# A change to a kernel

A Trainium2 kernel in raw Bass for eight cores. Each change is traced through the code before it is run; then its result is given, and at the end why.

## The inputs

From the reference program:

~~~python
kernel_name = 'mk_flamingo_gated_d1_seqx_r8_4e82dc'
~~~

The reference program's inputs, by name, type and shape, before any split over the cores:

~~~text
x: float32 [128, 64, 128]
ctx_1024: float32 [128, 64, 128]
mask_BxS2_bf1: bool [128, 64]
g_xattn: float32 [1]
g_ffn: float32 [1]
L0_xattn_gm: float32 [128]
L0_xattn_bm: float32 [128]
L0_xattn_gl: float32 [128]
L0_xattn_bl: float32 [128]
L0_xattn_Wq: float32 [128, 1024]
L0_xattn_Wk: float32 [128, 1024]
L0_xattn_Wv: float32 [128, 1024]
L0_xattn_Wo: float32 [1024, 128]
L0_ffn_U1: float32 [128, 32]
L0_ffn_V1: float32 [32, 512]
L0_ffn_b1: float32 [512]
L0_ffn_U2: float32 [512, 32]
L0_ffn_V2: float32 [32, 128]
L0_ffn_b2: float32 [128]
~~~

## The kernel

This version passes the check below. Parts that the changes do not touch are left out, as marked.

~~~python
from contextlib import ExitStack
import numpy as np
import concourse.bass as bass
from concourse import mybir
F32 = mybir.dt.float32
F32R = mybir.dt.float32r
BF16 = mybir.dt.bfloat16
U8 = mybir.dt.uint8
ALU = mybir.AluOpType
ACT = mybir.ActivationFunctionType
AX_X = mybir.AxisListType.X
NCORES = 8
P = 128
EPS = 1e-5
MASKED = 3.0e38
WARMING = 10
THIRDS = 3
GM, BM, GL, BL, G_XATTN, G_FFN, B1 = 0, 1, 2, 3, 4, 5, 6
GAMMA, BETA, B2 = 0, 1, 2
def flamingo_gated_block(
    nc: bass.Bass,
    kv_in: bass.AP,
# ... lines 23 to 35 left out
):
    NB, D = kv_in.shape[1:]
    F = mask.shape[0] // NB
    Q = P - F
    KV = F + Q
    NC = wqT.shape[1]
    H = 2 * NC
    DH = P // 2
    R3, DFF = v1.shape
    FC, RANK = u2.shape[1:]
    GB = 4
    NG = NB // GB
    GT = GB * Q
    TG = GT // P
    HB = NC // 2
    W2 = H * Q // 2
    SCALE = float(DH) ** -0.5
    N_COLS, N_ROWS = cols.shape[1], rows.shape[1]
    assert D == P and Q == DH and W2 == 512 and 2 * GT == 512 and FC == 4 and NG == 4 and TG == 2
    assert R3 == THIRDS * RANK and FC * RANK == P
    def wait(eng, sem, count):
        if count > 0:
            eng.wait_ge(sem, count)
    with ExitStack() as stack:
        def sb(name, shape, dt=F32):
            return stack.enter_context(nc.sbuf_tensor(name, shape, dt))
        def sem(name):
            return stack.enter_context(nc.semaphore(name))
        w_qk = sb("w_qk", [P, 2, NC, D])
        w_vo = sb("w_vo", [P, 2, NC, D])
        raw = sb("raw", [P, NB, D])
        x1 = sb("x1", [P, NB // 2, D])
        kv = sb("kv", [P, 2, GB, D])
        kv_hi = sb("kv_hi", [P, 2, GB, D], F32R)
        kv_lo = sb("kv_lo", [P, 2, GB, D], F32R)
        kvT = sb("kvT", [P, 2, GB, KV])
        latT_hi = sb("latT_hi", [P, 2, GB, Q], F32R)
        latT_lo = sb("latT_lo", [P, 2, GB, Q], F32R)
# ... lines 74 to 76 left out
        b_lo = sb("b_lo", [P, H, D], F32R)
        tT = sb("tT", [P, 2, GB, H, Q])
        probs = sb("probs", [P, 2, NC, KV])
        pt_hi = sb("pt_hi", [P, H * Q], F32R)
        pt_lo = sb("pt_lo", [P, H * Q], F32R)
        u_hi = sb("u_hi", [P, 2, H, GB, Q], F32R)
        u_lo = sb("u_lo", [P, 2, H, GB, Q], F32R)
        yT = sb("yT", [P, GT])
# ... lines 85 to 90 left out
        ident = sb("ident", [P, P])
# ... lines 92 to 100 left out
        kv_st = sb("kv_st", [P, 2, GB, 6])
        kv_mv = sb("kv_mv", [P, 2, GB, 2])
# ... lines 103 to 113 left out
        gelu = w_qk[:, :, :, :].rearrange("p a (c t) d -> p a c (t d)", c=FC)
        xhat = w_vo[:, 0, :, :]
        x1_b2 = w_vo[:, 1, :, :]
        fin = raw[:, 0:NB // 2, :]
        ones = tT[:, 1, 0, 0:4, :].rearrange("p h q -> p (h q)").bitcast(BF16)
        xT_hi = a_lo[:, 0:2 * TG, :].rearrange("p (e t) d -> p e (t d)", e=2)
        xT_lo = a_lo[:, 2 * TG:4 * TG, :].rearrange("p (e t) d -> p e (t d)", e=2)
        r_stack = a_lo[0:R3, 4 * TG:6 * TG, :].rearrange("p (e t) d -> p e (t d)", e=2)
        b_sum = (raw[:, NB // 2:NB // 2 + 4, :], raw[:, NB // 2 + 4:NB // 2 + 8, :], kv[:, 1, :, :], kvT[:, 0, :, :])
        u_last = tT[:, 0, :, :, :].rearrange("p b h q -> p (b h q)").rearrange("p (h b q) -> p h b q", h=H, b=GB)
        s_sb = kv[:, 0, :, :].rearrange("p (e t) d -> p e (t d)", e=2)
        r_mid, r_end = slice(RANK, 2 * RANK), slice(2 * RANK, R3)
        def of_unit(tile, n):
            m = n // 2
            return tile[:, :, :].rearrange("p (c e) d -> p e c d", e=2)[:, n % 2, 4 * m:4 * m + 4, :]
        def tiles_of(i):
            first = TG * i if i < NG - 1 else TG * (NG - 1) + i - (NG - 1)
            return range(first, first + (TG if i < NG - 1 else 1))
        def in_pair(i):
            first = tiles_of(i)[0] % TG
            return min(i, NG - 1) % 2, slice(first, first + len(tiles_of(i)))
        def by_head(bank):
            return bank[:, :].rearrange("p (c d) -> p c d", d=D)
        bank = [stack.enter_context(nc.psum_tensor(f"bank{n}", [P, 512], F32)) for n in range(8)]
        sc_bank, tr_bank, u_bank, t_bank, y_bank = bank[0:2], bank[2:4], bank[4:6], bank[6], bank[7]
        FOLD_A = bank[0:4]
        T0_BANKS = [bank[n] for n in (4, 5, 6, 7)]
        KVT_BANKS = [t_bank, tr_bank[0], y_bank, t_bank]
        FOLD_B = [bank[n] for n in (4, 5, 7, 7)]
        XT_BANKS = [t_bank, t_bank, t_bank, y_bank, y_bank]
        YN_BANKS = [t_bank, t_bank, y_bank]
        Y_LAST = bank[0:2]
        H_BANKS = [(bank[n], bank[n + 1]) for n in (2, 2, 2, 0)]
        s_bank = bank[4]
        O_BANKS = [bank[n] for n in (5, 5, 5, 5, 6)]
        raw_in = [sem(f"raw_in{n}") for n in range(3)]
# ... lines 150 to 165 left out
        ln_var = sem("ln_var")
        ln_rstd = sem("ln_rstd")
        z_done = sem("z_done")
        kv_scaled = sem("kv_scaled")
        kv_done = sem("kv_done")
        kv_hi_done = sem("kv_hi_done")
        kv_lo_done = sem("kv_lo_done")
        kvT_done = sem("kvT_done")
        kvT_out = sem("kvT_out")
        latT_hi_done = sem("latT_hi_done")
# ... lines 176 to 190 left out
        exp_done = sem("exp_done")
        rsum_done = sem("rsum_done")
        probs_done = sem("probs_done")
        pT_done = sem("pT_done")
        pT_hi_done = sem("pT_hi_done")
        pT_lo_done = sem("pT_lo_done")
        u_done = sem("u_done")
        u_hi_done = sem("u_hi_done")
        u_lo_done = sem("u_lo_done")
# ... lines 200 to 227 left out
        RAW_OF = (0, 1, 2, 2)
        block = stack.enter_context(nc.Block())
        @block.sync
        def _(sp):
            sp.dma_start(raw[:, 0:GB, :], kv_in[:, 0:GB, :]).then_inc(raw_in[0], 16)
            for n in range(2):
                pairs = slice(NC // 2 * n, NC // 2 * (n + 1))
                sp.dma_start(w_qk[:, 1, pairs, :], wkT[:, pairs, :]).then_inc(wqk_in[n], 16)
            for n in range(2):
                sp.wait_ge(wqk_in[n], 32)
            sp.dma_start(mask_u8[:, :, :].rearrange("p b f -> p (b f)"),
                         mask.partition_broadcast(P)).then_inc(mask_in, 16)
            sp.dma_start(raw[:, GB:2 * GB, :], kv_in[:, GB:2 * GB, :]).then_inc(raw_in[1], 16)
            for i, w in enumerate((wvT, wo)):
                sp.dma_start(w_vo[:, i, :, :], w).then_inc(wvo_in, 16)
            sp.dma_start(row[:, :, :], rows).then_inc(rows_in, 16)
            sp.dma_start(raw[:, 2 * GB:NB, :], kv_in[:, 2 * GB:NB, :]).then_inc(raw_in[2], 16)
            sp.dma_start(x1[:, :, :], x_in).then_inc(x_in_done, 16)
            sp.wait_ge(fold_a, 4)
            for dst, src in ((u1_sb[:, :], u1), (v1_sb, v1), (u2_sb[:, :, :], u2), (v2_sb[:, :], v2)):
                sp.dma_start(dst, src).then_inc(ffn_w_in, 16)
            for i in range(NG + 1):
                tiles = slice(tiles_of(i)[0], tiles_of(i)[-1] + 1)
                sp.wait_ge(fin_done, i + 1)
                sp.dma_start(out[:, tiles, :], fin[:, tiles, :]).then_inc(stored, 16)
            sp.wait_ge(stored, 16 * (NG + 1))
        @block.tensor
        def _(pe):
# ... lines 256 to 263 left out
            def kv_transposes(g):
                pe.wait_ge(z_done, g + 1)
                if g == 1:
                    pe.wait_ge(a_lo_done, 3)
                elif g == 2:
                    pe.wait_ge(b_lo_done, 4)
                elif g == 3:
                    pe.wait_ge(t_out, NC * (g - 1))
                for b in range(GB):
                    mm = pe.transpose(KVT_BANKS[g][:, b * P:(b + 1) * P], kv[:, g % 2, b, :], ident[:, :])
                mm.then_inc(kvT_done, 1)
            def t_pair(dst, g, p):
                for n in range(2):
                    h = 2 * p + n
                    mm = split3(dst[:, n * GT:(n + 1) * GT], a_hi[:, h, :], a_lo[:, h, :],
                                latT_hi[:, g % 2, :, :].rearrange("p b q -> p (b q)"),
                                latT_lo[:, g % 2, :, :].rearrange("p b q -> p (b q)"))
                return mm
# ... lines 282 to 306 left out
            def t_beside(g, p):
                if p == 0:
                    pe.wait_ge(latT_lo_done, g + 1)
                    if g == 1:
                        pe.wait_ge(t0_out_act, NC // 2)
                    elif g == 2:
                        pe.wait_ge(t_out, NC)
                    else:
                        pe.wait_ge(kvT_out, 2 * g + 2)
                else:
                    pe.wait_ge(t_out, NC * (g - 1) + p)
                    if p == NC - 2:
                        wait(pe, x1_done, g - 2)
                t_pair(t_bank, g, p).then_inc(t_done, 1)
            def u_half(s, h):
                e, b = s // GB % 2, s % GB
                if b == 0 and h == 0:
                    pe.wait_ge(kv_lo_done, s // GB + 1)
                pe.wait_ge(pT_lo_done, 2 * s + h + 1)
                if s == 0:
                    pe.wait_ge(b_lo_done, h + 1)
                wait(pe, u_lo_done if s <= NB - GB else u_hi_done, 2 * (s - 1) + h + 1)
                half = slice(h * W2, (h + 1) * W2)
                split3(u_bank[h][:, :], kv_hi[:, e, b, :], kv_lo[:, e, b, :], pt_hi[:, half],
                       pt_lo[:, half]).then_inc(u_done, 1)
            def p_transposes(s, h):
                pe.wait_ge(probs_done, 2 * s + h + 1)
                for n in range(HB):
                    mm = pe.transpose(tr_bank[h][:, n * P:(n + 1) * P], probs[:, s % 2, HB * h + n, :], ident[:, :])
                mm.then_inc(pT_done, 1)
# ... lines 337 to 350 left out
            def y_transposes(g):
                pe.wait_ge(yT_out, g + 1)
                if g == 0:
                    pe.wait_ge(t_out, NC * (g + 2) + 6)
                elif g == 1:
                    pe.wait_ge(xT_lo_done, 1)
                for t in range(TG):
                    mm = pe.transpose(YN_BANKS[g][:, t * P:(t + 1) * P], yT[:, t * P:(t + 1) * P], ident[:, :])
                mm.then_inc(y_nat, 1)
# ... lines 360 to 389 left out
            def h_half(g, n):
                if n == 0:
                    pe.wait_ge(r_lo_done, g + 1)
                if g == 0:
                    pe.wait_ge(pT_lo_done, 2 * NB - 1 + n)
                elif g == 3:
                    pe.wait_ge(x1_done, NG + n)
                else:
                    pe.wait_ge(gelu_done, FC * (g - 1) + 2 * (n + 1))
# ... lines 399 to 463 left out
            for s in range(1, GB + 2):
                g, k = s // GB, s % GB
                scores(s, 0)
                t_beside(g + 1, 2 * k)
                if s >= 2:
                    u_half(s - 2, 0)
                scores(s, 1)
                p_transposes(s - 1, 0)
                t_beside(g + 1, 2 * k + 1)
                if s >= 2:
                    u_half(s - 2, 1)
                if s == GB - 1:
                    kv_transposes(2)
                p_transposes(s - 1, 1)
                if s <= 2:
                    b_fold(s + 1)
            for s in range(GB + 2, NB - GB):
                g, k = s // GB, s % GB
                scores(s, 0)
                t_beside(g + 1, 2 * k)
                u_half(s - 2, 0)
                scores(s, 1)
                p_transposes(s - 1, 0)
                t_beside(g + 1, 2 * k + 1)
                u_half(s - 2, 1)
                p_transposes(s - 1, 1)
                if s == 2 * GB + 2:
                    y_transposes(0)
                if s == 2 * GB - 1:
                    kv_transposes(3)
                y_quarter(s // GB - 1 - (k < 2), (k - 2) % 4)
            for s in range(NB - GB, NB):
                k = s % GB
                scores(s, 0)
                scores(s, 1)
                y_quarter(1 if k < 2 else 2, (k - 2) % 4)
                u_half(s - 2, 0)
                p_transposes(s - 1, 0)
                u_half(s - 2, 1)
                p_transposes(s - 1, 1)
                if k == 2:
                    y_transposes(1)
                if k == 3:
# ... lines 507 to 547 left out
        def _(act):
            def kv_transposed(g):
                e = g % 2
                act.wait_ge(kvT_done, g + 1)
                t_rows = KVT_BANKS[g][:, :].rearrange("p (b f) -> p b f", b=GB)
                act.activation(latT_hi[:, e, :, :], t_rows[:, :, F:KV], ACT.Identity, scale=col[:, GL:GL + 1],
                               bias=col[:, BL:BL + 1]).then_inc(latT_hi_done, 1)
                act.activation(kvT[:, e, :, F:KV], t_rows[:, :, F:KV], ACT.Identity, scale=col[:, GL:GL + 1],
                               bias=col[:, BL:BL + 1]).then_inc(kvT_out, 1)
                act.activation(kvT[:, e, :, 0:F], t_rows[:, :, 0:F], ACT.Identity, scale=col[:, GM:GM + 1],
                               bias=col[:, BM:BM + 1]).then_inc(kvT_out, 1)
# ... lines 559 to 567 left out
            def t_beside(g, p):
                act.wait_ge(t_done, NC * (g - 1) + p + 1)
                t_to_sbuf(t_bank, g % 2, p).then_inc(t_out, 1)
            def exp_half(s, h):
                e = s % 2
                act.wait_ge(max_done, 2 * s + h + 1)
                wait(act, pT_done, 2 * (s - 2) + h + 1)
                for n in range(HB):
                    c = HB * h + n
                    mm = act.activation(probs[:, e, c, :], sc_bank[h][:, n * P:(n + 1) * P], ACT.Exp,
                                        bias=neg_max[:, e, c:c + 1], accum_out=sums[:, e, c:c + 1])
                mm.then_inc(exp_done, 1)
            def pt_hi_half(s, h):
                act.wait_ge(pT_done, 2 * s + h + 1)
                act.activation(pt_hi[:, h * W2:(h + 1) * W2], tr_bank[h][:, :], ACT.Copy).then_inc(pT_hi_done, 1)
            def u_hi_half(s, h):
                act.wait_ge(u_done, 2 * s + h + 1)
                heads = slice(H // 2 * h, H // 2 * (h + 1))
                dst = u_hi[:, s // GB % 2, heads, s % GB, :] if s < NB - GB else u_last[:, heads, s % GB, :]
                act.activation(dst, u_bank[h][:, :].rearrange("p (h q) -> p h q", q=Q), ACT.Copy).then_inc(u_hi_done, 1)
            def y_to_sbuf(g):
                act.wait_ge(y_done, g + 1)
                wait(act, y_nat, g)
                act.activation(yT[:, :], y_bank[:, 0:GT], ACT.Copy).then_inc(yT_out, 1)
            def b_hi_part(n):
                act.wait_ge(fold_b, n + 1)
                act.activation(of_unit(b_hi, n), by_head(FOLD_B[n]), ACT.Copy).then_inc(b_hi_done, 1)
# ... lines 595 to 636 left out
            b_hi_part(1)
            for s in range(1, GB + 2):
                g, k = s // GB, s % GB
                t_beside(g + 1, 2 * k)
                if s >= 2:
                    u_hi_half(s - 2, 0)
                exp_half(s, 0)
                pt_hi_half(s - 1, 0)
                t_beside(g + 1, 2 * k + 1)
                exp_half(s, 1)
                if s == GB - 1:
                    kv_transposed(2)
                pt_hi_half(s - 1, 1)
                if s <= 2:
                    b_hi_part(s + 1)
                if s >= 2:
                    u_hi_half(s - 2, 1)
            for s in range(GB + 2, NB - GB):
                g, k = s // GB, s % GB
                t_beside(g + 1, 2 * k)
                exp_half(s, 0)
                if s == 2 * GB + 2:
                    y_to_sbuf(0)
                u_hi_half(s - 2, 0)
                t_beside(g + 1, 2 * k + 1)
                pt_hi_half(s - 1, 0)
                if s == 2 * GB - 1:
                    kv_transposed(3)
                exp_half(s, 1)
                pt_hi_half(s - 1, 1)
                u_hi_half(s - 2, 1)
            for s in range(NB - GB, NB):
                k = s % GB
                exp_half(s, 0)
                if k == 2:
                    xT_hi_part(0)
                u_hi_half(s - 2, 0)
                exp_half(s, 1)
                u_hi_half(s - 2, 1)
                pt_hi_half(s - 1, 0)
                if k == 1:
                    y_to_sbuf(1)
                pt_hi_half(s - 1, 1)
            u_hi_half(NB - 2, 0)
            pt_hi_half(NB - 1, 0)
            r_hi_part(0)
            pt_hi_half(NB - 1, 1)
            u_hi_half(NB - 2, 1)
            y_to_sbuf(2)
            u_hi_half(NB - 1, 0)
# ... lines 687 to 712 left out
        def _(dve):
            def statistics(g):
                dve.wait_ge(raw_in[RAW_OF[g]], 16)
                for b in range(GB):
                    mm = dve.bn_stats(kv_st[:, g % 2, b, :], raw[:, GB * g + b, :])
                mm.then_inc(ln_stats, 1)
            def mean_var(g):
                dve.wait_ge(ln_stats, g + 1)
                for b in range(GB):
                    mm = dve.bn_aggr(kv_mv[:, g % 2, b, :], kv_st[:, g % 2, b, :])
                mm.then_inc(ln_mean_var, 1)
# ... lines 724 to 727 left out
            def standardise(g):
                e = g % 2
                dve.wait_ge(ln_rstd, g + 1)
                wait(dve, kv_lo_done, g - 1)
                for b in range(GB):
                    mm = dve.tensor_scalar(kv[:, e, b, :], raw[:, GB * g + b, :], kv_mv[:, e, b, 0:1],
                                           kv_r[:, e, b:b + 1], ALU.subtract, ALU.mult)
                mm.then_inc(z_done, 1)
            def lat_lo(g):
                dve.wait_ge(kvT_out, 2 * g + 1)
                dve.tensor_tensor(latT_lo[:, g % 2, :, :], kvT[:, g % 2, :, F:KV], latT_hi[:, g % 2, :, :].bitcast(F32),
                                  ALU.subtract).then_inc(latT_lo_done, 1)
# ... lines 740 to 752 left out
            def mask_half(s, h):
                if s == 0:
                    dve.wait_ge(mask_done, 1)
                dve.wait_ge(scores_done, 2 * s + h + 1)
                v = sc_bank[h][:, :].rearrange("p (n f) -> p n f", n=HB)[:, :, 0:F]
                dve.tensor_tensor(v, v, mask_add[:, s, :].unsqueeze(1).to_broadcast([P, HB, F]),
                                  ALU.add).then_inc(masked, 1)
            def max_half(s, h):
                dve.wait_ge(masked, 2 * s + h + 1)
                dve.tensor_reduce(neg_max[:, s % 2, HB * h:HB * (h + 1)],
                                  sc_bank[h][:, :].rearrange("p (n f) -> p n f", n=HB), AX_X, ALU.max,
                                  negate=True).then_inc(max_done, 1)
            def rsum_half(s, h):
                dve.wait_ge(exp_done, 2 * s + h + 1)
                half = slice(HB * h, HB * (h + 1))
                dve.reciprocal(rsum[:, s % 2, half], sums[:, s % 2, half]).then_inc(rsum_done, 1)
            def pt_lo_half(s, h):
                half = slice(h * W2, (h + 1) * W2)
                dve.wait_ge(pT_hi_done, 2 * s + h + 1)
                dve.tensor_tensor(pt_lo[:, half], tr_bank[h][:, :], pt_hi[:, half].bitcast(F32),
                                  ALU.subtract).then_inc(pT_lo_done, 1)
            def u_lo_half(s, h):
                e, b, heads = s // GB % 2, s % GB, slice(H // 2 * h, H // 2 * (h + 1))
                dve.wait_ge(u_hi_done, 2 * s + h + 1)
                dve.tensor_tensor(u_lo[:, e, heads, b, :], u_bank[h][:, :].rearrange("p (h q) -> p h q", q=Q),
                                  u_hi[:, e, heads, b, :].bitcast(F32), ALU.subtract).then_inc(u_lo_done, 1)
# ... lines 779 to 791 left out
            def x1_statistics(i):
                dve.wait_ge(x1_done, i + 1)
                for tile in tiles_of(i):
                    mm = dve.bn_stats(x1_st[:, in_pair(i)[0], tile % TG, :], x1[:, tile, :])
                mm.then_inc(x1_stats, 1)
            def x1_mean(i):
                dve.wait_ge(x1_stats, i + 1)
                for tile in tiles_of(i):
                    e = in_pair(i)[0]
                    mm = dve.bn_aggr(x1_mv[:, e, tile % TG, :], x1_st[:, e, tile % TG, :])
                mm.then_inc(x1_mean_var, 1)
            def x1_variance(i):
                e, t = in_pair(i)
                dve.wait_ge(x1_mean_var, i + 1)
                dve.tensor_scalar(x1_w[:, e, t], x1_mv[:, e, t, 1], EPS, None, ALU.add).then_inc(x1_var, 1)
            def x1_normalised(i):
                dve.wait_ge(x1_rstd, i + 1)
                for tile in tiles_of(i):
                    e, t = in_pair(i)[0], tile % TG
                    mm = dve.tensor_scalar(xhat[:, tile, :], x1[:, tile, :], x1_mv[:, e, t, 0:1],
                                           x1_r[:, e, t:t + 1], ALU.subtract, ALU.mult)
                mm.then_inc(xhat_done, 1)
# ... lines 814 to 871 left out
            statistics(2)
            mean_var(2)
            rsum_half(0, 0)
            for s in range(1, GB + 2):
                g, k = s // GB, s % GB
                mask_half(s, 0)
                rsum_half(s - 1, 1)
                max_half(s, 0)
                if s >= 2:
                    pt_lo_half(s - 2, 1)
                if s >= 3:
                    u_lo_half(s - 3, 1)
                if k == 1:
# ... lines 885 to 891 left out
                    b_lo_part(s)
                if s == GB:
                    statistics(3)
                if s >= 2:
                    u_lo_half(s - 2, 0)
                if s == GB:
                    mean_var(3)
                pt_lo_half(s - 1, 0)
                rsum_half(s, 0)
                if k == 3:
                    lat_lo(2)
                if k == 2:
                    standardise(2)
            for s in range(GB + 2, NB - GB):
                g, k = s // GB, s % GB
                mask_half(s, 0)
                max_half(s, 0)
                rsum_half(s - 1, 1)
                pt_lo_half(s - 2, 1)
                u_lo_half(s - 3, 1)
                if s == 2 * GB + 3:
                    x1_statistics(0)
                mask_half(s, 1)
                max_half(s, 1)
                u_lo_half(s - 2, 0)
                rsum_half(s, 0)
                if s == 2 * GB + 3:
                    x1_mean(0)
                if s == 2 * GB - 1:
                    lat_lo(3)
                if s == 2 * GB + 3:
                    x1_variance(0)
                if s == 2 * GB + 2:
                    add_attention(0)
                pt_lo_half(s - 1, 0)
                if s == GB + 2:
                    standardise(3)
            rsum_half(NB - GB - 1, 1)
            pt_lo_half(NB - GB - 2, 1)
            for s in range(NB - GB, NB):
                k = s % GB
                mask_half(s, 0)
                max_half(s, 0)
                if k > 0:
                    pt_lo_half(s - 2, 0)
                mask_half(s, 1)
                if k > 0:
                    pt_lo_half(s - 2, 1)
                if k == 0:
                    u_lo_half(s - 3, 1)
                max_half(s, 1)
                if k == 1:
                    x1_normalised(0)
                if k == 2:
                    xT_lo_part(0)
                if k == 3:
                    add_attention(1)
                    x1_statistics(1)
                if k == 2:
                    ffn_lo()
                rsum_half(s, 0)
                if k == 3:
                    x1_mean(1)
                if k < 2:
                    u_lo_half(s - 2, 0)
                rsum_half(s, 1)
                if k < 2:
                    u_lo_half(s - 2, 1)
            pt_lo_half(NB - 2, 0)
            pt_lo_half(NB - 2, 1)
            x1_variance(1)
            x1_normalised(1)
            r_lo_part(0)
            pt_lo_half(NB - 1, 0)
            pt_lo_half(NB - 1, 1)
            add_attention(2)
            x1_statistics(2)
            xT_lo_part(1)
# ... lines 970 to 999 left out
        def _(pool):
            def norm_half(s, h):
                pool.wait_ge(rsum_done, 2 * s + h + 1)
                v = probs[:, s % 2, HB * h:HB * (h + 1), :]
                pool.tensor_tensor(v, v, rsum[:, s % 2, HB * h:HB * (h + 1)].unsqueeze(2).to_broadcast([P, HB, KV]),
                                   ALU.mult).then_inc(probs_done, 1)
            def scale_rows(g):
                if g == 0:
                    pool.wait_ge(rows_in, 16)
                pool.wait_ge(kvT_done, g + 1)
                pool.tensor_tensor(kv[:, g % 2, :, :], kv[:, g % 2, :, :],
                                   row[:, GAMMA:GAMMA + 1, :].to_broadcast([P, GB, D]), ALU.mult).then_inc(kv_scaled, 1)
            def shift_rows(g):
                pool.wait_ge(kv_scaled, g + 1)
                pool.tensor_tensor(kv[:, g % 2, :, :], kv[:, g % 2, :, :],
                                   row[:, BETA:BETA + 1, :].to_broadcast([P, GB, D]), ALU.add).then_inc(kv_done, 1)
            def rows_hi(g):
                pool.wait_ge(kv_done, g + 1)
                wait(pool, u_done, 2 * GB * (g - 1))
                pool.tensor_copy(kv_hi[:, g % 2, :, :], kv[:, g % 2, :, :]).then_inc(kv_hi_done, 1)
            def rows_lo(g):
                pool.wait_ge(kv_hi_done, g + 1)
                pool.tensor_tensor(kv_lo[:, g % 2, :, :], kv[:, g % 2, :, :], kv_hi[:, g % 2, :, :].bitcast(F32),
                                   ALU.subtract).then_inc(kv_lo_done, 1)
            def x1_with_b2(g):
                tiles = slice(TG * g, TG * (g + 1))
                pool.wait_ge(x1_done, g + 1 if g < NG - 1 else NG + 1)
# ... lines 1027 to 1041 left out
            def b_sum_part(n):
                heads = slice(4 * n, 4 * (n + 1))
                if n == 0:
                    pool.wait_ge(z_done, NG)
                    pool.wait_ge(b_lo_done, 4)
                elif n == 2:
                    pool.wait_ge(kv_lo_done, NG)
                elif n == 3:
                    pool.wait_ge(scores_done, 2 * (NB - GB))
                pool.tensor_tensor(b_sum[n], b_hi[:, heads, :].bitcast(F32), b_lo[:, heads, :].bitcast(F32),
                                   ALU.add).then_inc(b_sum_done, 1)
# ... lines 1053 to 1063 left out
            scale_rows(0)
            pool.wait_ge(gates_done, 1)
            pool.tensor_scalar(b2_gated[:, :], row[:, B2, :], tanh_g[:, 1:2], None, ALU.mult).then_inc(b2_done, 1)
            for part in (shift_rows, rows_hi, rows_lo):
                part(0)
            for s in range(NB):
                g, k = s // GB, s % GB
                if k == 1 and g + 2 < NG:
                    rstd(g + 2)
                if s == NB - GB:
                    ffn_hi()
                norm_half(s, 0)
                norm_half(s, 1)
                if k == 3 and g + 1 < NG:
                    rows_lo(g + 1)
                if k == 2 and g + 1 < NG:
                    rows_hi(g + 1)
                if k == 0 and g + 1 < NG:
                    scale_rows(g + 1)
                if k == 1 and g + 1 < NG:
# ... lines 1084 to 1097 left out
def kernel(x, ctx_1024, mask_BxS2_bf1, g_xattn, g_ffn, L0_xattn_gm, L0_xattn_bm, L0_xattn_gl, L0_xattn_bl,
# ... lines 1099 to 1103 left out
    B, Q, D = x.shape
    F = ctx.shape[1]
    NB = B // NCORES
# ... lines 1107 to 1115 left out
    shared = {
# ... lines 1117 to 1119 left out
        "u1": np.tile(u1, (1, THIRDS)), "v1": np.tile(np.asarray(L0_ffn_V1), (THIRDS, 1)),
        "u2": np.ascontiguousarray(u2.reshape(-1, P, u2.shape[1]).transpose(1, 0, 2)),
        "v2": np.tile(np.asarray(L0_ffn_V2), (u2.shape[0] // P, 1)),
# ... lines 1123 to 1134 left out
    args = [nc.dram_tensor(n, maps[0][n].shape, mybir.dt.from_np(maps[0][n].dtype), kind="ExternalInput").ap()
            for n in names]
    out = nc.dram_tensor("out", maps[0]["x_in"].shape, F32, kind="ExternalOutput").ap()
# ... lines 1138 to 1141 left out
~~~

## The check

Each version is built for the chip and then run in the instruction-level simulator with its race detector on. The run must end, and the outputs must be finite and agree with the reference within bounds. A version can fail by a data race, a semaphore race, a deadlock, NaN or inf, wrong values, a read of memory that it has not written, or a refusal by the build. The simulator fills memory that was never written with NaN and refuses most reads of bytes that still belong to an earlier tile.

## Change 1, to the kernel above

~~~diff
--- before.py
+++ after.py
@@ -14,6 +14,7 @@
 EPS = 1e-5
 MASKED = 3.0e38
 WARMING = 10
+NB_MOVED = 12
 THIRDS = 3
 GM, BM, GL, BL, G_XATTN, G_FFN, B1 = 0, 1, 2, 3, 4, 5, 6
 GAMMA, BETA, B2 = 0, 1, 2
@@ -49,6 +50,9 @@
     TG = GT // P
     HB = NC // 2
     W2 = H * Q // 2
+    BLK = 32
+    KB = P // BLK
+    MOVES = KB * (KB - 1)
     SCALE = float(DH) ** -0.5
     N_COLS, N_ROWS = cols.shape[1], rows.shape[1]
     assert D == P and Q == DH and W2 == 512 and 2 * GT == 512 and FC == 4 and NG == 4 and TG == 2
@@ -63,11 +67,8 @@
             return stack.enter_context(nc.semaphore(name))
         w_qk = sb("w_qk", [P, 2, NC, D])
         w_vo = sb("w_vo", [P, 2, NC, D])
-        raw = sb("raw", [P, NB, D])
+        kv = sb("kv", [P, NB, D])
         x1 = sb("x1", [P, NB // 2, D])
-        kv = sb("kv", [P, 2, GB, D])
-        kv_hi = sb("kv_hi", [P, 2, GB, D], F32R)
-        kv_lo = sb("kv_lo", [P, 2, GB, D], F32R)
         kvT = sb("kvT", [P, 2, GB, KV])
         latT_hi = sb("latT_hi", [P, 2, GB, Q], F32R)
         latT_lo = sb("latT_lo", [P, 2, GB, Q], F32R)
@@ -77,8 +78,10 @@
         b_lo = sb("b_lo", [P, H, D], F32R)
         tT = sb("tT", [P, 2, GB, H, Q])
         probs = sb("probs", [P, 2, NC, KV])
-        pt_hi = sb("pt_hi", [P, H * Q], F32R)
-        pt_lo = sb("pt_lo", [P, H * Q], F32R)
+        stage = sb("stage", [P, 2, KB, NC, BLK])
+        pt = sb("pt", [P, 2, KB, NC, BLK])
+        s_sb = sb("s_sb", [P, 2, GT])
+        b_sum_2 = sb("b_sum_2", [P, H // 4, D])
         u_hi = sb("u_hi", [P, 2, H, GB, Q], F32R)
         u_lo = sb("u_lo", [P, 2, H, GB, Q], F32R)
         yT = sb("yT", [P, GT])
@@ -114,14 +117,13 @@
         gelu = w_qk[:, :, :, :].rearrange("p a (c t) d -> p a c (t d)", c=FC)
         xhat = w_vo[:, 0, :, :]
         x1_b2 = w_vo[:, 1, :, :]
-        fin = raw[:, 0:NB // 2, :]
+        fin = kv[:, NB // 2:NB, :]
         ones = tT[:, 1, 0, 0:4, :].rearrange("p h q -> p (h q)").bitcast(BF16)
         xT_hi = a_lo[:, 0:2 * TG, :].rearrange("p (e t) d -> p e (t d)", e=2)
         xT_lo = a_lo[:, 2 * TG:4 * TG, :].rearrange("p (e t) d -> p e (t d)", e=2)
         r_stack = a_lo[0:R3, 4 * TG:6 * TG, :].rearrange("p (e t) d -> p e (t d)", e=2)
-        b_sum = (raw[:, NB // 2:NB // 2 + 4, :], raw[:, NB // 2 + 4:NB // 2 + 8, :], kv[:, 1, :, :], kvT[:, 0, :, :])
+        b_sum = (kv[:, 0:4, :], kv[:, 4:8, :], b_sum_2[:, :, :], kvT[:, 0, :, :])
         u_last = tT[:, 0, :, :, :].rearrange("p b h q -> p (b h q)").rearrange("p (h b q) -> p h b q", h=H, b=GB)
-        s_sb = kv[:, 0, :, :].rearrange("p (e t) d -> p e (t d)", e=2)
         r_mid, r_end = slice(RANK, 2 * RANK), slice(2 * RANK, R3)
         def of_unit(tile, n):
             m = n // 2
@@ -132,6 +134,12 @@
         def in_pair(i):
             first = tiles_of(i)[0] % TG
             return min(i, NG - 1) % 2, slice(first, first + len(tiles_of(i)))
+        def rows_of(n):
+            return slice(BLK * n, BLK * (n + 1))
+        def pt_half(s, h):
+            if s < NB_MOVED:
+                return pt[:, s % 2, :, HB * h:HB * (h + 1), :].rearrange("p g c q -> p c g q")
+            return pt[:, s % 2, 2 * h:2 * h + 2, :, :].rearrange("p g c q -> p (g c q)")
         def by_head(bank):
             return bank[:, :].rearrange("p (c d) -> p c d", d=D)
         bank = [stack.enter_context(nc.psum_tensor(f"bank{n}", [P, 512], F32)) for n in range(8)]
@@ -168,8 +176,6 @@
         z_done = sem("z_done")
         kv_scaled = sem("kv_scaled")
         kv_done = sem("kv_done")
-        kv_hi_done = sem("kv_hi_done")
-        kv_lo_done = sem("kv_lo_done")
         kvT_done = sem("kvT_done")
         kvT_out = sem("kvT_out")
         latT_hi_done = sem("latT_hi_done")
@@ -191,9 +197,12 @@
         exp_done = sem("exp_done")
         rsum_done = sem("rsum_done")
         probs_done = sem("probs_done")
+        blocks_done = sem("blocks_done")
+        pt_moved = [sem(f"pt_moved{n}") for n in range(2)]
         pT_done = sem("pT_done")
-        pT_hi_done = sem("pT_hi_done")
-        pT_lo_done = sem("pT_lo_done")
+        staged = sem("staged")
+        pt_out_act = sem("pt_out_act")
+        pt_out_dve = sem("pt_out_dve")
         u_done = sem("u_done")
         u_hi_done = sem("u_hi_done")
         u_lo_done = sem("u_lo_done")
@@ -229,7 +238,7 @@
         block = stack.enter_context(nc.Block())
         @block.sync
         def _(sp):
-            sp.dma_start(raw[:, 0:GB, :], kv_in[:, 0:GB, :]).then_inc(raw_in[0], 16)
+            sp.dma_start(kv[:, 0:GB, :], kv_in[:, 0:GB, :]).then_inc(raw_in[0], 16)
             for n in range(2):
                 pairs = slice(NC // 2 * n, NC // 2 * (n + 1))
                 sp.dma_start(w_qk[:, 1, pairs, :], wkT[:, pairs, :]).then_inc(wqk_in[n], 16)
@@ -237,15 +246,22 @@
                 sp.wait_ge(wqk_in[n], 32)
             sp.dma_start(mask_u8[:, :, :].rearrange("p b f -> p (b f)"),
                          mask.partition_broadcast(P)).then_inc(mask_in, 16)
-            sp.dma_start(raw[:, GB:2 * GB, :], kv_in[:, GB:2 * GB, :]).then_inc(raw_in[1], 16)
+            sp.dma_start(kv[:, GB:2 * GB, :], kv_in[:, GB:2 * GB, :]).then_inc(raw_in[1], 16)
             for i, w in enumerate((wvT, wo)):
                 sp.dma_start(w_vo[:, i, :, :], w).then_inc(wvo_in, 16)
             sp.dma_start(row[:, :, :], rows).then_inc(rows_in, 16)
-            sp.dma_start(raw[:, 2 * GB:NB, :], kv_in[:, 2 * GB:NB, :]).then_inc(raw_in[2], 16)
+            sp.dma_start(kv[:, 2 * GB:NB, :], kv_in[:, 2 * GB:NB, :]).then_inc(raw_in[2], 16)
             sp.dma_start(x1[:, :, :], x_in).then_inc(x_in_done, 16)
             sp.wait_ge(fold_a, 4)
             for dst, src in ((u1_sb[:, :], u1), (v1_sb, v1), (u2_sb[:, :, :], u2), (v2_sb[:, :], v2)):
                 sp.dma_start(dst, src).then_inc(ffn_w_in, 16)
+            for s in range(NB_MOVED):
+                e = s % 2
+                sp.wait_ge(staged, 2 * s + 2)
+                for g in range(KB):
+                    for b in range(KB):
+                        if b != g:
+                            sp.dma_start(pt[rows_of(b), e, g, :, :], stage[rows_of(g), e, b, :, :]).then_inc(pt_moved[e], 16)
             for i in range(NG + 1):
                 tiles = slice(tiles_of(i)[0], tiles_of(i)[-1] + 1)
                 sp.wait_ge(fin_done, i + 1)
@@ -270,7 +286,7 @@
                 elif g == 3:
                     pe.wait_ge(t_out, NC * (g - 1))
                 for b in range(GB):
-                    mm = pe.transpose(KVT_BANKS[g][:, b * P:(b + 1) * P], kv[:, g % 2, b, :], ident[:, :])
+                    mm = pe.transpose(KVT_BANKS[g][:, b * P:(b + 1) * P], kv[:, GB * g + b, :], ident[:, :])
                 mm.then_inc(kvT_done, 1)
             def t_pair(dst, g, p):
                 for n in range(2):
@@ -319,16 +335,16 @@
                         wait(pe, x1_done, g - 2)
                 t_pair(t_bank, g, p).then_inc(t_done, 1)
             def u_half(s, h):
-                e, b = s // GB % 2, s % GB
-                if b == 0 and h == 0:
-                    pe.wait_ge(kv_lo_done, s // GB + 1)
-                pe.wait_ge(pT_lo_done, 2 * s + h + 1)
+                if s % GB == 0 and h == 0:
+                    pe.wait_ge(kv_done, s // GB + 1)
+                if s < NB_MOVED:
+                    pe.wait_ge(pt_moved[s % 2], 16 * MOVES * (s // 2 + 1))
+                else:
+                    pe.wait_ge(pt_out_act if h == 0 else pt_out_dve, s - NB_MOVED + 1)
                 if s == 0:
                     pe.wait_ge(b_lo_done, h + 1)
                 wait(pe, u_lo_done if s <= NB - GB else u_hi_done, 2 * (s - 1) + h + 1)
-                half = slice(h * W2, (h + 1) * W2)
-                split3(u_bank[h][:, :], kv_hi[:, e, b, :], kv_lo[:, e, b, :], pt_hi[:, half],
-                       pt_lo[:, half]).then_inc(u_done, 1)
+                pe.matmul(u_bank[h][:, :], kv[:, s, :], pt_half(s, h), start=True, stop=True).then_inc(u_done, 1)
             def p_transposes(s, h):
                 pe.wait_ge(probs_done, 2 * s + h + 1)
                 for n in range(HB):
@@ -391,7 +407,7 @@
                 if n == 0:
                     pe.wait_ge(r_lo_done, g + 1)
                 if g == 0:
-                    pe.wait_ge(pT_lo_done, 2 * NB - 1 + n)
+                    pe.wait_ge(pt_out_act if n == 0 else pt_out_dve, NB - NB_MOVED)
                 elif g == 3:
                     pe.wait_ge(x1_done, NG + n)
                 else:
@@ -465,42 +481,40 @@
                 g, k = s // GB, s % GB
                 scores(s, 0)
                 t_beside(g + 1, 2 * k)
+                scores(s, 1)
+                t_beside(g + 1, 2 * k + 1)
                 if s >= 2:
                     u_half(s - 2, 0)
-                scores(s, 1)
-                p_transposes(s - 1, 0)
-                t_beside(g + 1, 2 * k + 1)
+                if s == GB - 1:
+                    kv_transposes(2)
                 if s >= 2:
                     u_half(s - 2, 1)
-                if s == GB - 1:
-                    kv_transposes(2)
-                p_transposes(s - 1, 1)
                 if s <= 2:
                     b_fold(s + 1)
             for s in range(GB + 2, NB - GB):
                 g, k = s // GB, s % GB
                 scores(s, 0)
                 t_beside(g + 1, 2 * k)
-                u_half(s - 2, 0)
                 scores(s, 1)
-                p_transposes(s - 1, 0)
                 t_beside(g + 1, 2 * k + 1)
-                u_half(s - 2, 1)
-                p_transposes(s - 1, 1)
                 if s == 2 * GB + 2:
                     y_transposes(0)
                 if s == 2 * GB - 1:
                     kv_transposes(3)
                 y_quarter(s // GB - 1 - (k < 2), (k - 2) % 4)
+                u_half(s - 2, 0)
+                u_half(s - 2, 1)
             for s in range(NB - GB, NB):
                 k = s % GB
                 scores(s, 0)
                 scores(s, 1)
                 y_quarter(1 if k < 2 else 2, (k - 2) % 4)
                 u_half(s - 2, 0)
-                p_transposes(s - 1, 0)
+                if s - 1 >= NB_MOVED:
+                    p_transposes(s - 1, 0)
                 u_half(s - 2, 1)
-                p_transposes(s - 1, 1)
+                if s - 1 >= NB_MOVED:
+                    p_transposes(s - 1, 1)
                 if k == 2:
                     y_transposes(1)
                 if k == 3:
@@ -571,15 +585,19 @@
             def exp_half(s, h):
                 e = s % 2
                 act.wait_ge(max_done, 2 * s + h + 1)
-                wait(act, pT_done, 2 * (s - 2) + h + 1)
+                if s - 2 < NB_MOVED:
+                    wait(act, blocks_done, 2 * (s - 2) + h + 1)
+                else:
+                    act.wait_ge(pT_done, 2 * (s - 2 - NB_MOVED) + h + 1)
                 for n in range(HB):
                     c = HB * h + n
                     mm = act.activation(probs[:, e, c, :], sc_bank[h][:, n * P:(n + 1) * P], ACT.Exp,
                                         bias=neg_max[:, e, c:c + 1], accum_out=sums[:, e, c:c + 1])
                 mm.then_inc(exp_done, 1)
-            def pt_hi_half(s, h):
-                act.wait_ge(pT_done, 2 * s + h + 1)
-                act.activation(pt_hi[:, h * W2:(h + 1) * W2], tr_bank[h][:, :], ACT.Copy).then_inc(pT_hi_done, 1)
+            def pt_to_sbuf(s):
+                act.wait_ge(pT_done, 2 * (s - NB_MOVED) + 1)
+                act.wait_ge(u_done, 2 * (s - 2) + 2)
+                act.activation(pt_half(s, 0), tr_bank[0][:, :], ACT.Copy).then_inc(pt_out_act, 1)
             def u_hi_half(s, h):
                 act.wait_ge(u_done, 2 * s + h + 1)
                 heads = slice(H // 2 * h, H // 2 * (h + 1))
@@ -637,50 +655,46 @@
             b_hi_part(1)
             for s in range(1, GB + 2):
                 g, k = s // GB, s % GB
+                if s >= 3:
+                    u_hi_half(s - 3, 1)
                 t_beside(g + 1, 2 * k)
-                if s >= 2:
-                    u_hi_half(s - 2, 0)
                 exp_half(s, 0)
-                pt_hi_half(s - 1, 0)
                 t_beside(g + 1, 2 * k + 1)
                 exp_half(s, 1)
                 if s == GB - 1:
                     kv_transposed(2)
-                pt_hi_half(s - 1, 1)
+                if s >= 2:
+                    u_hi_half(s - 2, 0)
                 if s <= 2:
                     b_hi_part(s + 1)
-                if s >= 2:
-                    u_hi_half(s - 2, 1)
             for s in range(GB + 2, NB - GB):
                 g, k = s // GB, s % GB
+                u_hi_half(s - 3, 1)
                 t_beside(g + 1, 2 * k)
                 exp_half(s, 0)
                 if s == 2 * GB + 2:
                     y_to_sbuf(0)
-                u_hi_half(s - 2, 0)
                 t_beside(g + 1, 2 * k + 1)
-                pt_hi_half(s - 1, 0)
+                exp_half(s, 1)
                 if s == 2 * GB - 1:
                     kv_transposed(3)
-                exp_half(s, 1)
-                pt_hi_half(s - 1, 1)
-                u_hi_half(s - 2, 1)
+                u_hi_half(s - 2, 0)
             for s in range(NB - GB, NB):
                 k = s % GB
+                u_hi_half(s - 3, 1)
                 exp_half(s, 0)
                 if k == 2:
                     xT_hi_part(0)
+                exp_half(s, 1)
                 u_hi_half(s - 2, 0)
-                exp_half(s, 1)
-                u_hi_half(s - 2, 1)
-                pt_hi_half(s - 1, 0)
+                if s - 1 >= NB_MOVED:
+                    pt_to_sbuf(s - 1)
                 if k == 1:
                     y_to_sbuf(1)
-                pt_hi_half(s - 1, 1)
+            u_hi_half(NB - 3, 1)
             u_hi_half(NB - 2, 0)
-            pt_hi_half(NB - 1, 0)
+            pt_to_sbuf(NB - 1)
             r_hi_part(0)
-            pt_hi_half(NB - 1, 1)
             u_hi_half(NB - 2, 1)
             y_to_sbuf(2)
             u_hi_half(NB - 1, 0)
@@ -714,7 +728,7 @@
             def statistics(g):
                 dve.wait_ge(raw_in[RAW_OF[g]], 16)
                 for b in range(GB):
-                    mm = dve.bn_stats(kv_st[:, g % 2, b, :], raw[:, GB * g + b, :])
+                    mm = dve.bn_stats(kv_st[:, g % 2, b, :], kv[:, GB * g + b, :])
                 mm.then_inc(ln_stats, 1)
             def mean_var(g):
                 dve.wait_ge(ln_stats, g + 1)
@@ -728,9 +742,8 @@
             def standardise(g):
                 e = g % 2
                 dve.wait_ge(ln_rstd, g + 1)
-                wait(dve, kv_lo_done, g - 1)
                 for b in range(GB):
-                    mm = dve.tensor_scalar(kv[:, e, b, :], raw[:, GB * g + b, :], kv_mv[:, e, b, 0:1],
+                    mm = dve.tensor_scalar(kv[:, GB * g + b, :], kv[:, GB * g + b, :], kv_mv[:, e, b, 0:1],
                                            kv_r[:, e, b:b + 1], ALU.subtract, ALU.mult)
                 mm.then_inc(z_done, 1)
             def lat_lo(g):
@@ -766,11 +779,16 @@
                 dve.wait_ge(exp_done, 2 * s + h + 1)
                 half = slice(HB * h, HB * (h + 1))
                 dve.reciprocal(rsum[:, s % 2, half], sums[:, s % 2, half]).then_inc(rsum_done, 1)
-            def pt_lo_half(s, h):
-                half = slice(h * W2, (h + 1) * W2)
-                dve.wait_ge(pT_hi_done, 2 * s + h + 1)
-                dve.tensor_tensor(pt_lo[:, half], tr_bank[h][:, :], pt_hi[:, half].bitcast(F32),
-                                  ALU.subtract).then_inc(pT_lo_done, 1)
+            def blocks_half(s, h):
+                e, pairs = s % 2, slice(HB * h, HB * (h + 1))
+                dve.wait_ge(probs_done, 2 * s + h + 1)
+                wait(dve, u_done, 2 * (s - 2) + 2)
+                dve.transpose(pt[:, e, :, pairs, :].rearrange("p b c q -> p c b q"),
+                              probs[:, e, pairs, :].rearrange("p c (b k) -> p c b k", b=KB)).then_inc(blocks_done, 1)
+            def pt_to_sbuf(s):
+                dve.wait_ge(pT_done, 2 * (s - NB_MOVED) + 2)
+                dve.wait_ge(u_done, 2 * (s - 2) + 2)
+                dve.tensor_copy(pt_half(s, 1), tr_bank[1][:, :]).then_inc(pt_out_dve, 1)
             def u_lo_half(s, h):
                 e, b, heads = s // GB % 2, s % GB, slice(H // 2 * h, H // 2 * (h + 1))
                 dve.wait_ge(u_hi_done, 2 * s + h + 1)
@@ -874,11 +892,11 @@
             rsum_half(0, 0)
             for s in range(1, GB + 2):
                 g, k = s // GB, s % GB
+                rsum_half(s - 1, 1)
+                blocks_half(s - 1, 0)
                 mask_half(s, 0)
-                rsum_half(s - 1, 1)
                 max_half(s, 0)
-                if s >= 2:
-                    pt_lo_half(s - 2, 1)
+                blocks_half(s - 1, 1)
                 if s >= 3:
                     u_lo_half(s - 3, 1)
                 if k == 1:
@@ -892,53 +910,51 @@
                     b_lo_part(s)
                 if s == GB:
                     statistics(3)
+                rsum_half(s, 0)
+                if s == GB:
+                    mean_var(3)
+                if k == 2:
+                    standardise(2)
+                if k == 3:
+                    lat_lo(2)
                 if s >= 2:
                     u_lo_half(s - 2, 0)
-                if s == GB:
-                    mean_var(3)
-                pt_lo_half(s - 1, 0)
-                rsum_half(s, 0)
-                if k == 3:
-                    lat_lo(2)
-                if k == 2:
-                    standardise(2)
             for s in range(GB + 2, NB - GB):
                 g, k = s // GB, s % GB
+                rsum_half(s - 1, 1)
+                blocks_half(s - 1, 0)
                 mask_half(s, 0)
                 max_half(s, 0)
-                rsum_half(s - 1, 1)
-                pt_lo_half(s - 2, 1)
+                blocks_half(s - 1, 1)
                 u_lo_half(s - 3, 1)
                 if s == 2 * GB + 3:
                     x1_statistics(0)
                 mask_half(s, 1)
                 max_half(s, 1)
-                u_lo_half(s - 2, 0)
-                rsum_half(s, 0)
                 if s == 2 * GB + 3:
                     x1_mean(0)
-                if s == 2 * GB - 1:
-                    lat_lo(3)
+                rsum_half(s, 0)
                 if s == 2 * GB + 3:
                     x1_variance(0)
                 if s == 2 * GB + 2:
                     add_attention(0)
-                pt_lo_half(s - 1, 0)
                 if s == GB + 2:
                     standardise(3)
-            rsum_half(NB - GB - 1, 1)
-            pt_lo_half(NB - GB - 2, 1)
+                if s == 2 * GB - 1:
+                    lat_lo(3)
+                u_lo_half(s - 2, 0)
             for s in range(NB - GB, NB):
                 k = s % GB
+                rsum_half(s - 1, 1)
+                if s - 1 < NB_MOVED:
+                    blocks_half(s - 1, 0)
                 mask_half(s, 0)
                 max_half(s, 0)
-                if k > 0:
-                    pt_lo_half(s - 2, 0)
+                if s - 1 < NB_MOVED:
+                    blocks_half(s - 1, 1)
+                if k < 3:
+                    u_lo_half(s - 3, 1)
                 mask_half(s, 1)
-                if k > 0:
-                    pt_lo_half(s - 2, 1)
-                if k == 0:
-                    u_lo_half(s - 3, 1)
                 max_half(s, 1)
                 if k == 1:
                     x1_normalised(0)
@@ -947,23 +963,20 @@
                 if k == 3:
                     add_attention(1)
                     x1_statistics(1)
+                rsum_half(s, 0)
                 if k == 2:
                     ffn_lo()
-                rsum_half(s, 0)
                 if k == 3:
                     x1_mean(1)
                 if k < 2:
                     u_lo_half(s - 2, 0)
-                rsum_half(s, 1)
-                if k < 2:
-                    u_lo_half(s - 2, 1)
-            pt_lo_half(NB - 2, 0)
-            pt_lo_half(NB - 2, 1)
+                if s - 1 >= NB_MOVED:
+                    pt_to_sbuf(s - 1)
+            rsum_half(NB - 1, 1)
             x1_variance(1)
             x1_normalised(1)
             r_lo_part(0)
-            pt_lo_half(NB - 1, 0)
-            pt_lo_half(NB - 1, 1)
+            pt_to_sbuf(NB - 1)
             add_attention(2)
             x1_statistics(2)
             xT_lo_part(1)
@@ -1003,24 +1016,22 @@
                 v = probs[:, s % 2, HB * h:HB * (h + 1), :]
                 pool.tensor_tensor(v, v, rsum[:, s % 2, HB * h:HB * (h + 1)].unsqueeze(2).to_broadcast([P, HB, KV]),
                                    ALU.mult).then_inc(probs_done, 1)
+            def stage_half(s, h):
+                e, pairs = s % 2, slice(HB * h, HB * (h + 1))
+                pool.wait_ge(blocks_done, 2 * s + h + 1)
+                if s >= 2:
+                    pool.wait_ge(pt_moved[e], 16 * MOVES * (s // 2))
+                pool.tensor_copy(stage[:, e, :, pairs, :], pt[:, e, :, pairs, :]).then_inc(staged, 1)
             def scale_rows(g):
                 if g == 0:
                     pool.wait_ge(rows_in, 16)
                 pool.wait_ge(kvT_done, g + 1)
-                pool.tensor_tensor(kv[:, g % 2, :, :], kv[:, g % 2, :, :],
+                pool.tensor_tensor(kv[:, GB * g:GB * (g + 1), :], kv[:, GB * g:GB * (g + 1), :],
                                    row[:, GAMMA:GAMMA + 1, :].to_broadcast([P, GB, D]), ALU.mult).then_inc(kv_scaled, 1)
             def shift_rows(g):
                 pool.wait_ge(kv_scaled, g + 1)
-                pool.tensor_tensor(kv[:, g % 2, :, :], kv[:, g % 2, :, :],
+                pool.tensor_tensor(kv[:, GB * g:GB * (g + 1), :], kv[:, GB * g:GB * (g + 1), :],
                                    row[:, BETA:BETA + 1, :].to_broadcast([P, GB, D]), ALU.add).then_inc(kv_done, 1)
-            def rows_hi(g):
-                pool.wait_ge(kv_done, g + 1)
-                wait(pool, u_done, 2 * GB * (g - 1))
-                pool.tensor_copy(kv_hi[:, g % 2, :, :], kv[:, g % 2, :, :]).then_inc(kv_hi_done, 1)
-            def rows_lo(g):
-                pool.wait_ge(kv_hi_done, g + 1)
-                pool.tensor_tensor(kv_lo[:, g % 2, :, :], kv[:, g % 2, :, :], kv_hi[:, g % 2, :, :].bitcast(F32),
-                                   ALU.subtract).then_inc(kv_lo_done, 1)
             def x1_with_b2(g):
                 tiles = slice(TG * g, TG * (g + 1))
                 pool.wait_ge(x1_done, g + 1 if g < NG - 1 else NG + 1)
@@ -1042,10 +1053,9 @@
             def b_sum_part(n):
                 heads = slice(4 * n, 4 * (n + 1))
                 if n == 0:
-                    pool.wait_ge(z_done, NG)
                     pool.wait_ge(b_lo_done, 4)
-                elif n == 2:
-                    pool.wait_ge(kv_lo_done, NG)
+                if n < 2:
+                    pool.wait_ge(u_done, 2 * GB * (n + 1))
                 elif n == 3:
                     pool.wait_ge(scores_done, 2 * (NB - GB))
                 pool.tensor_tensor(b_sum[n], b_hi[:, heads, :].bitcast(F32), b_lo[:, heads, :].bitcast(F32),
@@ -1064,20 +1074,18 @@
             scale_rows(0)
             pool.wait_ge(gates_done, 1)
             pool.tensor_scalar(b2_gated[:, :], row[:, B2, :], tanh_g[:, 1:2], None, ALU.mult).then_inc(b2_done, 1)
-            for part in (shift_rows, rows_hi, rows_lo):
-                part(0)
+            shift_rows(0)
             for s in range(NB):
                 g, k = s // GB, s % GB
                 if k == 1 and g + 2 < NG:
                     rstd(g + 2)
                 if s == NB - GB:
                     ffn_hi()
+                if 1 <= s <= NB_MOVED:
+                    stage_half(s - 1, 0)
+                    stage_half(s - 1, 1)
                 norm_half(s, 0)
                 norm_half(s, 1)
-                if k == 3 and g + 1 < NG:
-                    rows_lo(g + 1)
-                if k == 2 and g + 1 < NG:
-                    rows_hi(g + 1)
                 if k == 0 and g + 1 < NG:
                     scale_rows(g + 1)
                 if k == 1 and g + 1 < NG:
~~~

### Trace

**Step 1. Hunks in order.**
- Constants: `NB_MOVED = 12`, `BLK = 32`, `KB = 4`, `MOVES = 12`.
- Buffers: `raw`, `kv_hi`, `kv_lo`, `pt_hi` and `pt_lo` go. `kv` becomes [P,16,128]. `stage`, `pt`, `s_sb` and `b_sum_2` are new.
- Aliases: `fin` is kv[8:16]; `b_sum` is kv[0:4], kv[4:8], `b_sum_2`, kvT[0].
- Semaphores: `kv_hi_done`, `kv_lo_done`, `pT_hi_done`, `pT_lo_done` go. `blocks_done`, `pt_moved[2]`, `staged`, `pt_out_act`, `pt_out_dve` come.
- SP: 12 block DMAs per s below 12.
- PE: `u_half` is one fp32 matmul; `p_transposes` runs only for s = 12..15; `h_half(0)` waits differently.
- ACT, DVE: `u_hi_half(.,1)` and `u_lo_half` are reordered; `blocks_half` and `pt_to_sbuf` are new; standardise is in place.
- Pool: `stage_half` is new, `rows_hi`/`rows_lo` go, and the `b_sum_part` waits change.

**Step 2. Space.** W2 = 512 with Q = 64 gives H = 16, NC = 8, HB = 4; NG = 4 gives NB = 16. Removed bytes per partition: raw 8192, kv 4096, kv_hi and kv_lo 8192, pt_hi and pt_lo 8192, total 28672. Added: kv 8192, stage 4·8·32·2·4 = 8192, pt 8192, s_sb 2048, b_sum_2 2048, total 28672. Growth is zero.

**Step 3. Does the block transpose plus the moves make a full transpose?** The vector engine transposes 32×32 blocks inside each partition group. So pt[32g+k, b, c, q] = probs[32g+q, c, 32b+k]. The full transpose wants this block on rows b at index g. The DMA writes `pt[rows_of(b), e, g]` from `stage[rows_of(g), e, b]`, which is that. Diagonal blocks are already in place. `pt_half` reads (c, g, q), giving column c·128+32g+q, the same order as the old `tr_bank`. For s ≥ 12 the halves are 2·8·32 = 512 contiguous floats, written by `pt_to_sbuf` and read under the same view. The values agree.

**Step 4. Operand rules.** The output of `dve.transpose` has three free dims, (c,b,q) with steps 32, 256, 1, SBUF to SBUF. The matmul has a 512-column fp32 moving operand with three free dims, into one bank. Its output is [P,512] while the moving AP has more dims; element counts match. The Trainium skill does not say whether the builder wants equal ranks. Pool touches SBUF only. Each DMA has a slowest dim of 32 on both sides and steps partitions in dim 0 only.

**Step 5. Can a wait on `pt_moved` pass early, with 12 DMAs sharing it?** "DMA: Bandwidth & Descriptors" in the Trainium skill warns that intermediate counts prove nothing. For s = 0 the wait is 192, the full sum of its 12 DMAs. The DMAs of s = 2 need `staged` 6, and `stage_half(2)` waits `pt_moved[0] >= 192`. Hence no later increment can enter before the sum is full. At s = 10 the wait is 1152, after pool waited 960; same for odd s. SP issues s = 11 on staged 24.

**Step 6. Reuse of pt, stage and probs.** `blocks_half(s)` waits u_done 2(s-2)+2, both halves of the last reader. That reader followed the DMAs, which followed staging. `pt_to_sbuf(12)` waits u_done 22, the end of s = 10. `exp_half(s)` waits blocks_done of s-2 up to s = 13; for s = 14 it waits pT_done 1 and 2, posted by `p_transposes(12)`. Count for s=1,h=1 is 0, so there is no wait. `rsum` reuse is ordered through exp(s), after blocks(s-2), after norm(s-2). These accesses are all chained.

**Step 7. Does the in-place kv hold?** statistics(g) → ln_rstd → standardise → z_done → transposes → kvT_done → scale → shift → kv_done → `u_half` wait at s = 0, 4, 8, 12. b_sum[0] waits u_done 8 (s = 0..3 finished reading), b_sum[1] waits 16 (s = 4..7). `b_sum_2` is fresh, so the removed kv_lo wait protected nothing there. fin tiles sit on kv[8+i]. `h_half(0)` follows `pt_out_*` reaching 4, and the last tiles depend on attention of s = 15. Matmuls complete in order. The body of `finish` is left out.

**Step 8. Are increments still ordered?** rsum: (0,0), then (s-1,1), (s,0) each trip, last (15,1). u_hi: (s-2,0) at trip s, (s-2,1) at trip s+1, then (13,1), (14,0), (14,1). u_lo: (10,0) and (11,0) at trips 12 and 13; (9,1), (10,1), (11,1) under `k < 3` at trips 12..14, total 24. `u_half(12)` waits at most 24, and `u_half(13)` uses u_hi_done.

**Step 9. Deadlock, first trips.** Pool trip 1: stage(0) waits blocks(0) from DVE trip 1; norm(1,0) follows. DVE trip 2 blocks(1) needs that. PE trip 2 `u_half(0)` needs SP moves and b_lo_done 2, from DVE trip 1. SP's earlier `fold_a` wait is prologue work. Trip 3: `kv_transposes(2)` wants z_done 3 from DVE trip 2 and b_lo_done 4, whose calls are partly left out but precede `lat_lo(2)`.

**Step 10. Middle trip, s = 10.** PE: scores, t_beside(4), (5), `y_transposes(0)` wanting yT_out 1 and t_out 22. ACT: u_hi(7,1), t_beside(4), exp, y_to_sbuf(0) on y_done 1 from trip 9, t_beside(5). That gives 22. DVE add_attention(0) follows, then u_lo(8,0). No cycle. `y_quarter` now comes before `u_half(s-2)`: does it lose the u_lo wait `u_half` carried at s = 6? Its body is left out. In the passing code the order at s = 14 was already y_quarter(2,0) first, with no earlier `u_half` waiting for u_lo(11,0), so it needs a wait of its own there. For groups 0 and 1 the unseen line decides. Such a wait of 8 at s = 6 is met by DVE trip 6's u_lo(3,1).

**Step 11. The switch and the end.** Pool trip 12 stages 11, then norm(12). PE 13 transposes 12; ACT and DVE evacuate at the end of trip 13. PE 14 `u_half(12,h)` waits the evacuation before `p_transposes(13,h)` overwrites the bank, so bank reuse is covered. At 15, pT_done 5 and 6 arrive similarly. `h_half(0)` waits 4, and s = 12..15 gives 4 per engine. `pt_to_sbuf(15)` wants u_done 28, issued in PE trip 15. The PE tail is left out.

**Step 12. Where does pool call `b_sum_part`?** The call is left out. u_done 16 comes at PE trip 9, so a call for n = 1 before pool trip 8 would hang. Part 3 waits for scores of s = 11 and the old part 2 waited for rows of pool trip 11, which suggests late calls.

**Step 13. Weighing.** No printed line gives a fault. The riskiest access is the DMA write into `pt` under a matmul read, closed by `pe.wait_ge(pt_moved[s % 2], 16 * MOVES * (s // 2 + 1))` together with pool's wait before restaging. Remaining risks are the builder's view of the transpose and matmul shapes, and the unseen y_quarter wait and b_sum calls. A pass is forecast.

Verdict before the run: it passes the check (chance of passing: 80 in 100).

### Result

The version passed the check. It also gave the right result on a Trainium2 chip.

## Why change 1 passed

A near version failed with a data race:

~~~text
RaceCondition: Serialization hazard (Pool instruction with Q7 core 2 reading SBUF partitions 32-47 then Pool instruction with Q7 core 0 reading SBUF partitions 32-47): the earlier instruction is Pool instruction #18 and engine Pool is only synchronized with Pool instructions through #16 when the current instruction issues; two Q7 cores both reading, or both writing, the same 16 SBUF partitions at the same time can corrupt data and hang the Pool engine (seen on trn2 hardware). Make the Pool engine wait for the earlier instruction's completion before it issues the current one.
Earlier instruction:
[cut]
~~~

From that version to this one (the hunks that bear on the fault; 10 others are left out):

~~~diff
--- before.py
+++ after.py
@@ -258,11 +258,9 @@
             for s in range(NB_MOVED):
                 e = s % 2
-                sp.wait_ge(blocks_done, 2 * s + 2)
-                wait(sp, u_done, 2 * (s - 2) + 2)
+                sp.wait_ge(staged, 2 * s + 2)
                 for g in range(KB):
                     for b in range(KB):
                         if b != g:
-                            sp.dma_start(pt[rows_of(b), e, g, :, :], p_blocks[rows_of(g), e, b, :, :]
-                                         ).then_inc(pt_moved[e], 16)
+                            sp.dma_start(pt[rows_of(b), e, g, :, :], stage[rows_of(g), e, b, :, :]).then_inc(pt_moved[e], 16)
             for i in range(NG + 1):
                 tiles = slice(tiles_of(i)[0], tiles_of(i)[-1] + 1)
@@ -783,8 +783,6 @@
                 e, pairs = s % 2, slice(HB * h, HB * (h + 1))
                 dve.wait_ge(probs_done, 2 * s + h + 1)
-                if s >= 2 and h == 0:
-                    dve.wait_ge(pt_moved[e], 16 * MOVES * (s // 2))
-                    dve.wait_ge(pt_kept, KB * (s - 1))
-                dve.transpose(p_blocks[:, e, :, pairs, :].rearrange("p b c q -> p c b q"),
+                wait(dve, u_done, 2 * (s - 2) + 2)
+                dve.transpose(pt[:, e, :, pairs, :].rearrange("p b c q -> p c b q"),
                               probs[:, e, pairs, :].rearrange("p c (b k) -> p c b k", b=KB)).then_inc(blocks_done, 1)
             def pt_to_sbuf(s):
@@ -1020,10 +1017,10 @@
                 pool.tensor_tensor(v, v, rsum[:, s % 2, HB * h:HB * (h + 1)].unsqueeze(2).to_broadcast([P, HB, KV]),
                                    ALU.mult).then_inc(probs_done, 1)
-            def keep_blocks(s):
-                e = s % 2
-                pool.wait_ge(blocks_done, 2 * s + 2)
-                wait(pool, u_done, 2 * (s - 2) + 2)
-                for g in range(KB):
-                    pool.tensor_copy(pt[rows_of(g), e, g, :, :], p_blocks[rows_of(g), e, g, :, :]).then_inc(pt_kept, 1)
+            def stage_half(s, h):
+                e, pairs = s % 2, slice(HB * h, HB * (h + 1))
+                pool.wait_ge(blocks_done, 2 * s + h + 1)
+                if s >= 2:
+                    pool.wait_ge(pt_moved[e], 16 * MOVES * (s // 2))
+                pool.tensor_copy(stage[:, e, :, pairs, :], pt[:, e, :, pairs, :]).then_inc(staged, 1)
             def scale_rows(g):
                 if g == 0:
@@ -1086,5 +1083,6 @@
                     ffn_hi()
                 if 1 <= s <= NB_MOVED:
-                    keep_blocks(s - 1)
+                    stage_half(s - 1, 0)
+                    stage_half(s - 1, 1)
                 norm_half(s, 0)
                 norm_half(s, 1)
~~~

The change adds two Pool copies, one per half, on every moved step, and that is where it could most easily have broken. `pool.tensor_copy(stage[:, e, :, pairs, :], pt[:, e, :, pairs, :])` starts at partition 0 and spans all 128, as do the printed normalisation and row operations, so each Q7 core keeps the same 16 partitions from one Pool instruction to the next.

The near version's `keep_blocks` instead copied `p_blocks[rows_of(g), e, g, :, :]`. Cores are counted from the operand's start (a settled fact, matching the message). At g = 1, core 0 therefore reads partitions 32-47, which core 2 reads in a full-height instruction.

The message reports that pair: instruction #18, with Pool synchronized only through #16. The later access is the g = 1 copy, the only printed Pool instruction whose operand starts at partition 32. The earlier is likely `scale_rows(1)` or the `rstd(2)` work, since `blocks_done` already covers the norms before it.

The new version needs no quarter-height copy. `dve.transpose` writes straight into `pt`, leaving the diagonal blocks in place, and SP moves only `b != g` from `stage`. Refilling `stage` is held by `pool.wait_ge(pt_moved[e], 16 * MOVES * (s // 2))`, and reuse of `pt` by `wait(dve, u_done, 2 * (s - 2) + 2)`.

The trace in hindsight. The forecast was right. Steps 3, 5 and 6 carry the pass: block layout, full `pt_moved` sums (192 first, 1152 at s = 10) and reuse of `pt`. The trace never compared start partitions of neighbouring Pool instructions; step 4 says only that Pool touches SBUF, so the near version's hazard was left unexamined. Steps 7, 9, 10, 11 and 12 rested partly on left-out lines. The result settles the doubts on operand shapes, the unseen `y_quarter` wait and the `b_sum_part` calls for this version.

To carry over. When a change adds Pool copies on part of the partitions, map Q7 cores from each operand's start partition and compare them with the preceding Pool instructions not yet waited for. A full-height copy from partition 0 beside other full-height ones keeps the mapping fixed.
